# A change to a kernel

A Trainium2 kernel in raw Bass. Each change is traced through the code before it is run; then its result is given, and at the end why.

## The inputs

The reference program's inputs, by name, type and shape:

~~~text
x: float32 [8, 512, 512]
itok_B_0_15: int32 [8]
itok_B_34_63: int32 [8]
fside_Bx16xSxS_0: float32 [8, 16, 512, 512]
itok_B_0_7: int32 [8]
condB_dt: float32 [8]
mask_Bx1xSxS_bk0: bool [8, 1, 512, 512]
L0_cond_down_W: float32 [128, 512]
L0_cond_down_b: float32 [128]
L0_cond_up_W: float32 [512, 128]
L0_cond_up_b: float32 [512]
L0_cond_expert_W: float32 [16, 128, 128]
L0_cond_expert_b: float32 [16, 128]
L0_cond_domain_emb: float32 [16, 128]
L0_cond_ln_gamma: float32 [512]
L0_cond_ln_beta: float32 [512]
L1_cond_W_ada: float32 [512, 1024]
L1_cond_b_ada: float32 [1024]
L1_cond_Wq: float32 [512, 512]
L1_cond_bq: float32 [512]
L1_cond_Wk: float32 [512, 512]
L1_cond_bk: float32 [512]
L1_cond_Wv: float32 [512, 512]
L1_cond_bv: float32 [512]
L1_cond_Wo: float32 [512, 512]
L1_cond_bo: float32 [512]
L1_cond_W1: float32 [512, 2048]
L1_cond_b1: float32 [2048]
L1_cond_W2: float32 [2048, 512]
L1_cond_b2: float32 [512]
L1_cond_g2: float32 [512]
L1_cond_beta2: float32 [512]
L2_cond_Wi: float32 [8, 512, 2048]
L2_cond_bi: float32 [8, 2048]
L2_cond_Wo: float32 [8, 2048, 512]
L2_cond_bo: float32 [8, 512]
L2_cond_gamma: float32 [8, 512]
L2_cond_beta: float32 [8, 512]
L3_cond_A_grid: float32 [2, 512, 512]
L3_cond_B_grid: float32 [3, 512, 512]
~~~

## The kernel

This version passes the check below. Parts that the changes do not touch are left out, as marked.

~~~python
import math
from contextlib import ExitStack
import numpy as np
import concourse.bass as bass
from concourse import mybir
ALU = mybir.AluOpType
ACT = mybir.ActivationFunctionType
F32 = mybir.dt.float32
F16 = mybir.dt.float16
# ... lines 10 to 16 stand in the diff
T = S // P
C = D // P
NE0, A = 16, 128
H, HD = 16, 32
G = H // 4
FF = 2048
NF = FF // P
NE2 = 8
WS = 256.0
# ... lines 26 to 29 left out
class Banks:
    def __init__(self, order, unsignalled=()):
        self.uses = [0] * 8
        self.place = {}
        last = {bank: key for key, bank in order}
        self.first, seen = {}, set()
        for key, bank in order:
            self.first[key] = bank not in seen
            seen.add(bank)
            self.place[key] = (bank, self.uses[bank], last[bank])
            self.uses[bank] += key[0] not in unsignalled
            last[bank] = key
def rsqrt_steps(dve, link, v, y, a, seed_bits, v_bits, fused=True):
    link(dve.tensor_scalar(seed_bits, v_bits, -0.5, RSQRT_SEED, ALU.mult, ALU.add))
    for _ in range(3):
        link(dve.tensor_tensor(a, y, y, ALU.mult))
        if not fused:
            link(dve.tensor_tensor(a, a, v, ALU.mult))
            link(dve.tensor_scalar(a, a, -0.5, 1.5, ALU.mult, ALU.add))
            link(dve.tensor_tensor(y, a, y, ALU.mult))
            continue
# ... lines 51 to 103 stand in the diff
            return ctx.enter_context(nc.sbuf_tensor(name, shape, dt))
        def sem(name):
            return ctx.enter_context(nc.semaphore(name))
        wq, wk, wv, wo = ([sb(f"w{n}_{h}", [P, C, D], F16) for h in ("hi", "lo")] for n in "qkvo")
        wdown = [sb(f"wdown_{h}", [P, C, A], F16) for h in ("hi", "lo")]
        wup = [sb(f"wup_{h}", [P, D], F16) for h in ("hi", "lo")]
        wexp = [sb(f"wexp_{h}", [P, A], F16) for h in ("hi", "lo")]
        ident = sb("ident", [P, P], F32)
        ident_bf = sb("ident_bf", [P, P], BF16)
        down_b = sb("down_b", [P, 1], F32)
        bq, bk, bv = (sb(f"b{n}", [P, C], F32) for n in "qkv")
# ... lines 115 to 121 left out
        exp_raw = sb("exp_raw", [P, A], F32)
        exp_eff = sb("exp_eff", [P, A], F32)
        exp_vec = sb("exp_vec", [P, 2], F32)
        exp_bias = sb("exp_bias", [P, 1], F32)
# ... lines 126 to 155 stand in the diff
        freq = sb("freq", [P, 2], F32)
        ang = sb("ang", [P, C, B], F32)
        turns = sb("turns", [P, C, B], F32)
        emb = sb("emb", [P, C, B], F32)
        w_ada = bias[:, :, :, :].rearrange("p n t s -> p n (t s)")
        b_ada = x1[0:B, 0:2, :].rearrange("p t d -> p (t d)")
        rows = x1[0:B, 2:4, :].rearrange("p t d -> p (t d)")
# ... lines 163 to 168 left out
        psum = [ctx.enter_context(nc.psum_tensor(f"bank{i}", [P, S], F32)) for i in range(8)]
        full = [sem(f"bank{i}_full") for i in range(8)]
        raw_in = [sem(f"raw{i}_in") for i in range(2)]
# ... lines 172 to 180 left out
        bias_in = [sem(f"bias{i}_in") for i in range(NB)]
# ... lines 182 to 194 left out
        rows_ready = sem("ada_rows_ready")
        rows_out = sem("ada_rows_out")
        pool_chain = sem("pool_chain")
# ... lines 198 to 209 stand in the diff
        rstd_ready = sem("rstd_ready")
        gained = sem("gained")
        scaled0 = sem("scaled0")
        ln0_ready = sem("ln0_ready")
        scaled1 = sem("scaled1")
# ... lines 215 to 221 stand in the diff
        ctx_ready = sem("ctx_ready")
        ctx_hi = sem("ctx_hi")
        ctx_split = sem("ctx_split")
        x2_ready = sem("x2_ready")
        x2_out = sem("x2_out")
# ... lines 227 to 234 stand in the diff
            for s in BEGUN[name]:
                eng.sem_inc(s, 1)
# ... lines 237 to 244 stand in the diff
            bank, _, last = banks.place[key]
            signal, per, k = read_by(last)
            if last[0] == "S":
                k += last[1] * T
            if last[0] == "T":
                k += last[1] * T // 2
            pe.wait_ge(signal, base.get(signal, 0) + it * per + (0 if banks.first[key] else k + 1))
            return psum[bank]
        def arrived(eng, it, key):
            bank, before, _ = banks.place[key]
            eng.wait_ge(full[bank], it * banks.uses[bank] + before + 1)
            return psum[bank]
        def full_of(key):
            return full[banks.place[key][0]]
        FIRST = [("xT", c) for c in range(C)] + [("down",), ("expert",)] + [("up", t) for t in range(T)]
        FIRST += [("x1T", c) for c in range(C)]
        FIRST_BANK = {key: i if i < 6 else i - 6 for i, key in enumerate(FIRST)}
        def before_it(it):
            return 0 if it is None else it + 1
        def l0_tile(eng, it, key):
            if it is None:
                eng.wait_ge(first_full, FIRST.index(key) + 1)
                return psum[FIRST_BANK[key]]
            return arrived(eng, it, key)
        WEIGHTS = [("down_WT", wdown), ("up_WT", wup), ("Wq", wq), ("Wk", wk), ("Wv", wv), ("Wo", wo)]
# ... lines 270 to 276 stand in the diff
            n = tile.shape[-1] * (tile.shape[1] if len(tile.shape) == 3 else 1)
            v = raw[:, i % 2, :, :].rearrange("p t s -> p (t s)")[:, 0:n]
            return v.rearrange("p (c n) -> p c n", c=tile.shape[1]) if len(tile.shape) == 3 else v
        @block.sync
        def _(sp):
# ... lines 282 to 294 left out
            def load_weight(i):
# ... lines 296 to 298 left out
                src = a[name]
                if len(hi.shape) == 3 and name != "down_WT":
                    src = src.rearrange("(c p) n -> p c n", p=P)
                sp.dma_start(raw_view(i, hi), src).then_inc(raw_in[i % 2], 16)
# ... lines 303 to 306 left out
            load_expert(slice(0, 1))
            for dst, src in VECS:
                sp.dma_start(dst, src).then_inc(vec_in, 16)
# ... lines 310 to 315 left out
            sp.dma_start(ada_rows, rows).then_inc(rows_out, 16)
            sp.wait_ge(rows_out, 16)
            load_ada(0)
            load_weight(4)
            load_weight(5)
            with sp.Fori(0, B) as it:
# ... lines 322 to 329 stand in the diff
                sp.wait_ge(x1b_ready, it * T + T)
                sp.wait_ge(x1_hi, it * C + C)
                load_x(nxt)
                sp.wait_ge(x1_ready, it * T + T)
                load_expert(bass.ds(nxt, 1))
# ... lines 335 to 347 stand in the diff
        def _(pool):
            pool.memset(ident[:, :], 0.0).then_inc(ident_set, 1)
            pool.wait_ge(ident_set, 1)
            pool.affine_select(out=ident[:, :], in_=ident[:, :], compare_op=ALU.not_equal, fill=1.0, base=0,
                               pattern=[[-1, P]], channel_multiplier=1).then_inc(ident_set, 1)
            pool.wait_ge(ident_set, 2)
            pool.tensor_copy(ident_bf[:, :], ident[:, :]).then_inc(ident_set, 1)
# ... lines 355 to 360 left out
            def rstd_of_norm(base, q, which):
                def link(ins):
                    pool_link(base, ins)
                    pool.sem_inc(pool_carrier, 1)
                pool.wait_ge(stats_ready, q * (2 * T) + (which + 1) * T)
                pool.sem_inc(pool_carrier, 1)
# ... lines 367 to 376 left out
                l0_tile(pool, it, ("xT", C - 1))
# ... lines 378 to 400 left out
            with pool.Fori(0, B) as it:
                pool.wait_ge(x2_out, 1 + it * 64)
# ... lines 403 to 407 left out
        def _(pe):
            begin(pe, "tensor")
            pe.wait_ge(ident_set, 3)
            def three(out, w, x, first, last):
                pe.matmul(out, w[0], x[0], start=first, stop=False)
                pe.matmul(out, w[0], x[1], start=False, stop=False)
                return pe.matmul(out, w[1], x[0], start=False, stop=last)
            def transposes(bank, c):
                for t in range(T):
                    mm = pe.transpose(bank[:, t * P:(t + 1) * P], xin[:, t, c * P:(c + 1) * P], ident[:, :])
                return mm
            def l0_products(it, key):
                q = before_it(it)
                name, i = key[0], key[-1]
                bank = psum[FIRST_BANK[key]] if it is None else claim(pe, it, key)
                if name == "xT":
                    pe.wait_ge(x_in, q * 16 + 16)
                    mm = transposes(bank, i)
                if name == "x1T":
                    pe.wait_ge(x1_ready, q * T + T)
                    mm = transposes(bank, i)
                if name == "down":
                    pe.wait_ge(xT_split, q * C + C)
                    for c in range(C):
                        mm = three(bank[:, :], [w[:, c, :] for w in wdown], [x[:, c, :] for x in xT], c == 0, c == C - 1)
                if name == "expert":
                    pe.wait_ge(expert_ready, q + 1)
                    pe.wait_ge(g_split, q + 1)
                    mm = three(bank[:, :], [w[:, :] for w in wexp], hT, True, True)
                if name == "up":
                    pe.wait_ge(e_split, q + 1)
                    mm = three(bank[:, :], [x[:, i * P:(i + 1) * P] for x in hT], [w[:, :] for w in wup], True, True)
                mm.then_inc(first_full if it is None else full_of(key), 1)
# ... lines 441 to 446 left out
            for i in range(2):
                for c in range(C):
                    mm = pe.matmul(psum[6 + i][0:B, :], emb[:, c, :], w_ada[:, c, i * D:(i + 1) * D],
                                   start=(c == 0), stop=(c == C - 1))
                mm.then_inc(ada_full, 1)
# ... lines 452 to 454 left out
            with pe.Fori(0, B) as it:
                pe.wait_ge(x1T_split, it * C + C)
                for name, w in (("q", wq), ("k", wk)):
                    for m in range(C):
                        bank = claim(pe, it, (name, m))
                        for c in range(C):
                            mm = three(bank[:, :], [p[:, c, m * P:(m + 1) * P] for p in w],
                                       [x[:, c, :] for x in x1T], c == 0, c == C - 1)
                        mm.then_inc(full_of((name, m)), 1)
                for t in range(T):
                    if t == 2:
                        for c in range(C):
                            l0_products(it, ("xT", c))
                    bank = claim(pe, it, ("v", t))
                    for c in range(C):
                        mm = three(bank[:, :], [x[:, c, t * P:(t + 1) * P] for x in x1T],
                                   [p[:, c, :] for p in wv], c == 0, c == C - 1)
# ... lines 472 to 528 stand in the diff
            def l0_part(it, key):
                q = before_it(it)
                if key[0] == "xT":
                    bank = l0_tile(act, it, key)
                    act.activation(xT[0][:, key[1], :], bank[:, :], ACT.Copy).then_inc(x_hi, 1)
                if key[0] == "x1T":
                    bank = l0_tile(act, it, key)
                    act.activation(x1T[0][:, key[1], :], bank[:, :], ACT.Copy).then_inc(x1_hi, 1)
                if key[0] == "down":
                    bank = l0_tile(act, it, key)
                    act.activation(hid32[:, :], bank[:, :], ACT.Gelu, scale=1.0 / WS, bias=down_b[:, :])\
                        .then_inc(hid_ready, 1)
                if key[0] == "expert":
                    act.wait_ge(expert_ready, q + 1)
                    act.wait_ge(g_split, q + 1)
                    bank = l0_tile(act, it, key)
                    act.activation(hid32[:, :], bank[:, :], ACT.Identity, scale=1.0 / WS, bias=exp_bias[:, :])\
                        .then_inc(hid_ready, 1)
                if key[0] in ("scale0", "scale1"):
                    which, t = int(key[0] == "scale1"), key[1]
                    act.wait_ge(rstd_ready, q * 2 + which + 1)
                    act.activation(xin[:, t, :], xin[:, t, :], ACT.Identity, scale=rstd[:, t:t + 1],
                                   bias=shift[:, t:t + 1]).then_inc(scaled1 if which else scaled0, 1)
            def weight_hi(i):
                hi = WEIGHTS[i][1][0]
                act.wait_ge(raw_in[i % 2], 16 * (i // 2 + 1))
                act.activation(weight_view(hi), raw_view(i, hi), ACT.Copy, scale=WS).then_inc(weights_hi, 1)
# ... lines 556 to 562 left out
            for key in FIRST[:C + 2]:
                l0_part(None, key)
            weight_hi(2)
            weight_hi(3)
            for t in range(T):
                l0_part(None, ("scale0", t))
            for t in range(T):
                l0_part(None, ("scale1", t))
            weight_hi(4)
            weight_hi(5)
            act.wait_ge(weights_split, len(WEIGHTS))
# ... lines 574 to 589 stand in the diff
                            l0_part(it, ("xT", c))
# ... lines 591 to 621 stand in the diff
                    act.wait_ge(x2_ready, 1 + it * T + t + 1)
                    act.dma_start(x2_dram[it, t * P:(t + 1) * P, :], x1[:, t, :]).then_inc(x2_out, 16)
            act.wait_ge(x2_out, 1 + B * 64)
        @block.vector
        def _(dve):
            links = [0]
            def chained(base):
                def link(ins):
                    links[0] += 1
                    ins.then_inc(chain, 1)
                    dve.wait_ge(chain, base + links[0])
# ... lines 633 to 640 left out
            lo, k = ang[:, 0:2, :], turns[:, 0:2, :]
# ... lines 642 to 645 left out
            hi, over = ang[:, 2:4, :], turns[:, 2:4, :]
# ... lines 647 to 658 left out
            def weight_lo(i):
                hi, lo = WEIGHTS[i][1]
                dve.wait_ge(weights_hi, i + 1)
                dve.scalar_tensor_tensor(out=weight_view(lo), in0=raw_view(i, hi), scalar=WS, in1=weight_view(hi),
                                         op0=ALU.mult, op1=ALU.subtract).then_inc(weights_split, 1)
            def l0_part(link, it, part):
# ... lines 665 to 677 left out
                if name == "xT":
                    bank = psum[FIRST_BANK[part] if it is None else banks.place[part][0]]
                    dve.wait_ge(x_hi, q * C + i + 1)
                    dve.tensor_tensor(xT[1][:, i, :], bank[:, :], xT[0][:, i, :], ALU.subtract).then_inc(xT_split, 1)
                if name in ("g", "e"):
                    dve.wait_ge(hid_ready, q * 2 + (1 if name == "g" else 2))
                    link(dve.tensor_copy(hT[0], hid32[:, :]))
                    dve.tensor_tensor(hT[1], hid32[:, :], hT[0], ALU.subtract)\
                        .then_inc(g_split if name == "g" else e_split, 1)
                if name == "y":
                    bank = l0_tile(dve, it, ("up", i))
                    dve.wait_ge(xb_ready, q * T + i + 1)
                    dve.scalar_tensor_tensor(out=xin[:, i, :], in0=bank[:, :], scalar=1.0 / WS, in1=xin[:, i, :],
                                             op0=ALU.mult, op1=ALU.add).then_inc(y_ready, 1)
                if name in ("stats0", "stats1"):
                    dve.wait_ge(y_ready if name == "stats0" else ln0_ready, q * T + i + 1)
                    link(dve.bn_stats(stats[:, i, :], xin[:, i, :]))
                    dve.sem_inc(carrier, 1)
                    dve.bn_aggr(mv[:, i, :], stats[:, i, :]).then_inc(stats_ready, 1)
                if name == "x1T":
                    bank = psum[FIRST_BANK[part] if it is None else banks.place[part][0]]
                    dve.wait_ge(x1_hi, q * C + i + 1)
                    dve.tensor_tensor(x1T[1][:, i, :], bank[:, :], x1T[0][:, i, :], ALU.subtract).then_inc(x1T_split, 1)
# ... lines 701 to 709 left out
            for part in DVE_L0.values():
                l0_part(link, None, part)
                if part == ("stats0", T - 1):
# ... lines 713 to 717 left out
                    dve.tensor_scalar(rows[:, 0:D], rows[:, 0:D], 1.0, None, ALU.add).then_inc(rows_ready, 1)
                if part in (("stats0", T - 1), ("stats1", T - 1)):
                    which = int(part[0] == "stats1")
                    weight_lo(todo.pop(0))
                    if which:
                        dve.wait_ge(ada_in, 16)
                    for t in range(T):
                        dve.wait_ge((scaled0, scaled1)[which], t + 1)
                        dve.tensor_tensor(xin[:, t, :], xin[:, t, :], (ln_g[:, :], ada[:, 0, :])[which], ALU.mult)\
# ... lines 727 to 729 left out
            for c in range(C):
                l0_part(link, None, ("x1T", c))
            before = links[0]
# ... lines 733 to 792 stand in the diff
                    bank = arrived(dve, it, ("wo", t))
                    dve.wait_ge(x1b_ready, it * T + t + 1)
                    dve.scalar_tensor_tensor(out=x1[:, t, :], in0=bank[:, :], scalar=1.0 / WS, in1=x1[:, t, :],
                                             op0=ALU.mult, op1=ALU.add).then_inc(x2_ready, 1)
            assert links[0] == LINKS_A, [0, links[0]]
STEPS = 2 * NF
# ... lines 799 to 807 left out
def ffn_pass(nc, a, x2_dram, out):
    order, ring = [], 0
# ... lines 810 to 823 left out
    banks = Banks(order)
    with ExitStack() as ctx:
        def sb(name, shape, dt):
            return ctx.enter_context(nc.sbuf_tensor(name, shape, dt))
        def sem(name):
            return ctx.enter_context(nc.semaphore(name))
        w1 = [sb(f"w1_{h}", [P, C, FF], F16) for h in ("hi", "lo")]
        w2 = [sb(f"w2_{h}", [P, NF, D], F16) for h in ("hi", "lo")]
        wl = [sb(f"wl_{h}", [P, NW, 2 * D], F16) for h in ("hi", "lo")]
        raw = sb("raw2", [P, 2, 2 * D], F32)
        ident = sb("ident2", [P, P], F32)
# ... lines 835 to 845 left out
        xT = [sb(f"x3T_{h}", [P, C, S], F16) for h in ("hi", "lo")]
        g32 = sb("g32", [P, 2, S], F32)
        gT = [sb(f"g2T_{h}", [P, 4, S], F16) for h in ("hi", "lo")]
# ... lines 849 to 853 left out
        vsp = [sb(f"vsp_{h}", [P, T, D], F16) for h in ("hi", "lo")]
        msp = [sb(f"msp_{h}", [P, T, D], F16) for h in ("hi", "lo")]
# ... lines 856 to 862 left out
        psum = [ctx.enter_context(nc.psum_tensor(f"ffn_bank{i}", [P, S], F32)) for i in range(8)]
        full = [sem(f"ffn_bank{i}_full") for i in range(8)]
# ... lines 865 to 908 left out
        carrier = sem("ffn_wait_carrier")
        block = ctx.enter_context(nc.Block())
        BEGUN = {"vector": (sum_ready, chunk_split, y_done, r_ready, g_split),
                 "gpsimd": (beta_prod,), "scalar": (gelu_ready, out_ready, *out_stored)}
        base = {s: 1 for sems in BEGUN.values() for s in sems}
        base[h2T_split] = C
        def begin(eng, name):
            for s in BEGUN[name]:
                eng.sem_inc(s, 1)
        def claim(pe, it, key):
            bank, _, last = banks.place[key]
            k = last[1]
            signal, per = {"h2T": (h2T_split, C), "x3T": (x3T_split, C), "up": (gelu_ready, STEPS),
                           "L3": (sum_ready, T)}[last[0]]
            pe.wait_ge(signal, base.get(signal, 0) + it * per + (0 if banks.first[key] else k + 1))
            return psum[bank]
        def arrived(eng, it, key):
            bank, before, _ = banks.place[key]
            eng.wait_ge(full[bank], it * banks.uses[bank] + before + 1)
            return psum[bank]
        def full_of(key):
            return full[banks.place[key][0]]
# ... lines 931 to 936 left out
        for c in range(C):
            for half in range(2):
                cols = slice(half * 1024, (half + 1) * 1024)
                PIECES.append((a["W1"][c * P:(c + 1) * P, cols], w1[0][:, c, cols], w1[1][:, c, cols]))
        for k in range(0, NF, 2):
            src = a["W2"][k * P:(k + 2) * P, :].rearrange("(k p) n -> p k n", p=P)
            PIECES.append((src, w2[0][:, k:k + 2, :], w2[1][:, k:k + 2, :]))
        RAWS = [raw[:, 0, :], raw[:, 1, :]]
        RAWS += [v.rearrange("p k d -> p (k d)") for v in (prod[:, 0:2, :], prod[:, 2:4, :], tmp[:, :, :], outt[:, :, :])]
        NR = len(RAWS)
# ... lines 947 to 951 left out
        def stencil_load(sp, it, kind, t):
            rows = slice(t * P, (t + 1) * P)
            if kind == "alpha":
# ... lines 955 to 958 left out
                for i, g in enumerate((0, 2, 4)):
                    sp.dma_start(grid[:, i, :], a["grids"][g, rows, :]).then_inc(alpha_in, 16)
            else:
                into = grid
# ... lines 963 to 966 left out
                if after_loop(it):
                    into = x2n
                for i, g in enumerate((1, 3)):
                    sp.dma_start(into[:, i, :], a["grids"][g, rows, :]).then_inc(beta_in, 16)
        @block.sync
        def _(sp):
            sp.dma_start(idx[:, :], a["idx2"].rearrange("(o b) -> o b", o=1)).then_inc(idx_in, 16)
            sp.dma_start(x2n[:, :, :], x2_dram[0].rearrange("(t p) d -> p t d", p=P)).then_inc(x2_in, 16)
            for dst, src in COLS:
                sp.dma_start(dst, src).then_inc(vec_in, 16)
            sp.dma_start(dmat[:, :, :], a["dmat"]).then_inc(dmat_in, 16)
            sp.dma_start(halo_w[:, :], a["halo"]).then_inc(dmat_in, 16)
            for i, (src, _, _) in enumerate(PIECES):
                if i >= NR:
                    sp.wait_ge(w_split, i - NR + 1)
                sp.dma_start(piece_raw(i), src).then_inc(w_raw_in[i % NR], 16)
            sp.wait_ge(w_split, len(PIECES))
            sp.wait_ge(idx_clipped, 1)
            with sp.Fori(0, B) as it:
                e = sp.value_load(idx[0:1, bass.ds(it, 1)], min_val=0, max_val=NE2 - 1)
                def load_chunk(k):
                    sp.wait_ge(chunk_split, 1 + it * NF + max(0, k - 1))
                    sp.dma_start(raw[:, k % 2, :], a["W_l2"][e, k]).then_inc(chunk_in[k % 2], 16)
# ... lines 990 to 1027 left out
        def beta_products(pool, it, t):
            pool.wait_ge(beta_in, (it * T + t + 1) * 32)
            into, grids = (h2, x2n) if after_loop(it) else (prod, grid)
# ... lines 1031 to 1094 left out
            def three(out, w, x, first, last):
                pe.matmul(out, w[0], x[0], start=first, stop=False)
                pe.matmul(out, w[0], x[1], start=False, stop=False)
                return pe.matmul(out, w[1], x[0], start=False, stop=last)
# ... lines 1099 to 1233 left out
                def link(ins):
                    mark(ins)
                    dve.wait_ge(chain, base + links[0])
# ... lines 1237 to 1398 left out
def four_layers(nc, a, out):
    ada_rows = nc.dram_tensor("ada_rows", (B, 2 * D), F32).ap()
    x2 = nc.dram_tensor("x2_rows", (B, S, D), F32).ap()
# ... lines 1402 to 1423 left out
    half = D // 2
# ... lines 1425 to 1457 left out
~~~

## The check

Each version is built for the chip and then run in the instruction-level simulator with its race detector on. The run must end, and the outputs must be finite and agree with the reference within bounds. A version can fail by a data race, a semaphore race, a deadlock, NaN or inf, wrong values, a read of memory that it has not written, or a refusal by the build. The simulator fills memory that was never written with NaN and refuses most reads of bytes that still belong to an earlier tile.

## Change 1, to the kernel above

~~~diff
--- before.py
+++ after.py
@@ -10,7 +10,7 @@
 BF16 = mybir.dt.bfloat16
 I32 = mybir.dt.int32
 U8 = mybir.dt.uint8
-LINKS_A = 26
+LINKS_A = 18
 LINKS_B = 134
 P = 128
 B, S, D = 8, 512, 512
@@ -51,53 +51,42 @@
         link(dve.scalar_tensor_tensor(out=a, in0=a, scalar=-0.5, in1=v, op0=ALU.mult, op1=ALU.mult))
         link(dve.scalar_tensor_tensor(out=y, in0=a, scalar=1.5, in1=y, op0=ALU.add, op1=ALU.mult))
 HT = H * T
-LAG_T = 5
-LAG_PV = 3
-RING_H = 5
-SLOTS_ALL = HT + 11
-def pv_slot(g, kb):
-    return T * (4 * g + 3) + kb + LAG_T + LAG_PV
-def rinv_slot(g):
-    return 4 * T * (g + 1) + 2
-def groups_before(h):
-    return (h - RING_H) // 4 + 1 if h >= RING_H else 0
-def turn_slot(g):
-    return 4 * T * (g + 1) + 4
-def ctx_slot(g):
-    return pv_slot(g, T - 1) + 1
-PE_L0 = {4: ("expert",)} | {8 + 2 * t: ("up", t) for t in range(T)}
-ACT_L0 = {5: ("expert",)} | {31 + 2 * t: ("scale0", t) for t in range(T)} \
-    | {56 + 2 * t: ("scale1", t) for t in range(T)}
-DVE_L0 = {2: ("g",), 6: ("e",)} | {9 + 2 * t: ("y", t) for t in range(T)} \
-    | {19 + 2 * t: ("stats0", t) for t in range(T)} | {45 + 2 * t: ("stats1", t) for t in range(T)}
+NQ = G * T
+SLOTS_ALL = NQ + 4
+NR = 3
+def pv_parts(u):
+    return [(v, kb) for v in range(NQ // 2) for kb in range(T) if 2 * v + 3 + kb // 2 == u]
+UP_SLOTS = (2, 3, 4, 6)
+PE_L0 = {4: ("expert",)} | {4 * u: ("up", t) for t, u in enumerate(UP_SLOTS)}
+ACT_L0 = {4: ("expert",)} | {36 + 2 * t: ("scale0", t) for t in range(T)} \
+    | {57 + 2 * t: ("scale1", t) for t in range(T)}
+DVE_L0 = {2: ("g",), 6: ("e",)} | {4 * u + 1: ("y", t) for t, u in enumerate(UP_SLOTS)} \
+    | {26 + 2 * t: ("stats0", t) for t in range(T)} | {50 + 2 * t: ("stats1", t) for t in range(T)}
+def extras(table, u):
+    return [table[n] for n in range(T * u, T * u + T) if n in table]
 def attention_slots():
     order, ring = [], 0
-    for n in range(SLOTS_ALL):
-        if n < HT:
-            order.append((("S", n // T, n % T), n % 3))
-        if n in PE_L0:
-            order.append((PE_L0[n], 3 + ring % 3))
+    for u in range(SLOTS_ALL):
+        if u < NQ:
+            order += [(("S", u, i), i) for i in range(4)]
+        for v, kb in pv_parts(u):
+            if v % 2 == 0 and kb == 0:
+                order.append((("ctx", v // 2), 7))
+        keys = extras(PE_L0, u) + [("R", g) for g in range(G) if u == 4 * g + 5]
+        keys += [("T", u - 1, i) for i in range(4)] if 0 < u <= NQ else []
+        for key in keys:
+            order.append((key, 4 + ring % 3))
             ring += 1
-        if 0 <= n - LAG_T < HT:
-            m = n - LAG_T
-            order.append((("T", m // T, m % T), 3 + ring % 3))
-            ring += 1
-        for g in range(G):
-            if n == pv_slot(g, 0):
-                order.append((("ctx", g), 6 + g % 2))
-            if n == turn_slot(g):
-                order.append((("R", g), 3 + ring % 3))
-                ring += 1
     return order
 def attention_pass(nc, a, ada_rows, x2_dram):
-    order = [(("q", c), c) for c in range(C)]
-    order += [(("k", c), 4 + c) for c in range(C)]
-    order += [(("v", t), t) for t in range(2)]
-    order += [(("xT", c), 4 + c) for c in range(C)]
-    order += [(("v", t), t) for t in range(2, T)] + [(("down",), 4)]
+    order = [(("q", c), 4 + c) for c in range(C)]
+    order += [(("k", c), c) for c in range(C)]
+    order += [(("v", t), 4 + t) for t in range(2)]
+    order += [(("xT", c), c) for c in range(C)]
+    order += [(("v", t), 4 + t) for t in range(2, T)] + [(("down",), 4)]
     order += attention_slots()
-    order += [(("x1T", c), 3 + c) for c in range(C)]
-    order += [(("wo", t), (0, 1, 2, 7)[t]) for t in range(T)]
+    order += [(("x1T", c), 4 + c) for c in range(C)]
+    order += [(("wo", t), t) for t in range(T)]
     banks = Banks(order, ("ctx",))
     with ExitStack() as ctx:
         def sb(name, shape, dt):
@@ -126,30 +115,25 @@
         xin = sb("xin", [P, T, D], F32)
         x1 = sb("x1", [P, T, D], F32)
         xT = [sb(f"xT_{h}", [P, C, S], F16) for h in ("hi", "lo")]
-        q_st = sb("q_st", [P, H, S], F16)
-        k_st = sb("k_st", [P, H, S], F16)
+        q32 = sb("q32", [P, C, S], F32)
+        k32 = sb("k32", [P, C, S], F32)
         v32 = sb("v32", [P, T, D], F32)
         mask_raw = sb("mask_raw", [P, T, S], U8)
         mask_add = sb("mask_add", [P, T, S], BF16)
         NB = 4
         bias = sb("bias", [P, NB, 2, S], F32)
-        NT = 4
-        negs = sb("negs", [P, NT, S], F32)
-        nmax = sb("nmax", [P, 2, T], F32)
+        tiles = sb("tiles", [P, 4 * NR, S], F32)
+        nmax = sb("nmax", [P, 2, 4], F32)
         rsum = sb("rsum", [P, T, H], F32)
         rinv = sb("rinv", [P, T, 4], F32)
         rinv_x = sb("rinv_x", [P, T, P], F32)
         rinv_T = sb("rinv_T", [P, S], F32)
         ctx32 = sb("ctx32", [P, S], F32)
-        prob = sb("prob", [P, 2, T, S], F32)
-        pT = sb("pT", [P, RING_H, T, S], F32)
-        qT, kT = ([pT[:, w, 2 * h:2 * h + 2, :].rearrange("p t s -> p (t s)").bitcast(F16)
-                   .rearrange("p (c s) -> p c s", c=C) for h in range(2)] for w in range(2))
+        pT = sb("pT", [P, 2, 4, T, 2 * P], F32)
         hid32 = rinv_T
         hT = [ctx32[:, h * D // 2:(h + 1) * D // 2].bitcast(F16) for h in range(2)]
-        f32t = negs
-        raw = prob
-        x1T = [prob[:, 0, 2 * h:2 * h + 2, :].rearrange("p t s -> p (t s)").bitcast(F16)
+        raw = tiles[:, 0:8, :].rearrange("p (w t) s -> p w t s", w=2)
+        x1T = [tiles[:, 4 + 2 * h:6 + 2 * h, :].rearrange("p t s -> p (t s)").bitcast(F16)
                .rearrange("p (c s) -> p c s", c=C) for h in range(2)]
         steps_i = sb("steps_i", [P, B], I32)
         steps = sb("steps", [P, B], F32)
@@ -198,12 +182,11 @@
         pool_carrier = sem("pool_wait_carrier")
         xT_split = sem("xT_split")
         x1T_split = sem("x1T_split")
-        f32_ready = sem("f32_ready")
+        q32_ready = sem("q32_ready")
+        k32_ready = sem("k32_ready")
         g_split = sem("g_split")
         e_split = sem("e_split")
-        qk_split = sem("qk_split")
         v32_ready = sem("v32_ready")
-        qk_stacked = sem("qk_stacked")
         xb_ready = sem("xb_ready")
         y_ready = sem("y_ready")
         scored = sem("scored")
@@ -215,7 +198,7 @@
         x1_ready = sem("x1_ready")
         x1b_ready = sem("x1b_ready")
         prob_ready = sem("prob_ready")
-        pT_ready = [sem("pT_even_ready"), sem("pT_odd_ready")]
+        pT_ready = [sem("pT_even_ready_by_act"), sem("pT_odd_ready_by_dve")]
         pv_done = sem("pv_done")
         rinv_ready = sem("rinv_ready")
         rinv_T_ready = sem("rinv_T_ready")
@@ -227,8 +210,8 @@
         chain = sem("dve_chain")
         carrier = sem("wait_carrier")
         block = ctx.enter_context(nc.Block())
-        BEGUN = {"vector": (x2_ready, pT_ready[0], ctx_ready, scored, ctx_split),
-                 "scalar": (x2_out, prob_ready, pT_ready[1], v32_ready), "tensor": (pv_done,)}
+        BEGUN = {"vector": (x2_ready, pT_ready[1], ctx_ready, scored, ctx_split),
+                 "scalar": (x2_out, prob_ready, pT_ready[0], v32_ready), "tensor": (pv_done,)}
         base = {s: 1 for sems in BEGUN.values() for s in sems}
         base |= {xT_split: C, hid_ready: 2, y_ready: T, x1T_split: C}
         def begin(eng, name):
@@ -237,8 +220,8 @@
         def read_by(key):
             name, k = key[0], key[-1] if len(key) > 1 else 0
             return {"xT": (xT_split, C, k), "down": (hid_ready, 2, 0), "expert": (hid_ready, 2, 1),
-                    "up": (y_ready, T, k), "x1T": (x1T_split, C, k), "q": (f32_ready, 8, k),
-                    "k": (f32_ready, 8, 4 + k), "v": (v32_ready, T, k), "S": (scored, H * T, k),
+                    "up": (y_ready, T, k), "x1T": (x1T_split, C, k), "q": (q32_ready, C, k),
+                    "k": (k32_ready, C, k), "v": (v32_ready, T, k), "S": (scored, H * T, k),
                     "T": (pT_ready[k % 2], H * T // 2, k // 2), "R": (rinv_T_ready, G, k),
                     "ctx": (ctx_ready, G, k), "wo": (x2_ready, T, k)}[name]
         def claim(pe, it, key):
@@ -270,7 +253,6 @@
         VECS = [(down_b[:, :], a["down_b"]), (bq[:, :], a["bq"]), (bk[:, :], a["bk"]), (bv[:, :], a["bv"]),
                 (up_b[:, :], a["up_b"].partition_broadcast(P)), (ln_g[:, :], a["ln_g"].partition_broadcast(P)),
                 (ln_b[:, :], a["ln_b"].partition_broadcast(P)), (bo[:, :], a["bo"].partition_broadcast(P))]
-        SLOTS = [(0, 0, 0), (1, 1, 0), (2, 0, 1)]
         def weight_view(tile):
             return tile[:, :, :] if len(tile.shape) == 3 else tile[:, :]
         def raw_view(i, tile):
@@ -322,8 +304,8 @@
                 nxt = (it + 1) % B
                 def load_bias(n):
                     sp.wait_ge(scored, 1 + it * (T * H) + max(0, 2 * (n - NB) + 2))
-                    h, j = n // 2, n % 2
-                    src = a["bias"][it, h, j * 2 * P:(j + 1) * 2 * P, :].rearrange("(t p) s -> p t s", p=P)
+                    u, h = n // 2, 4 * (n // 8) + 2 * (n % 2)
+                    src = a["bias"][it, h:h + 2, (u % T) * P:(u % T + 1) * P, :].rearrange("h p s -> p h s")
                     sp.dma_start(bias[:, n % NB, :, :], src).then_inc(bias_in[n % NB], 16)
                 for n in range(NB):
                     load_bias(n)
@@ -335,13 +317,6 @@
                 load_ada(nxt)
                 sp.wait_ge(mask_ready, it * 1 + 1)
                 load_mask(nxt)
-                for which, (parts, stack) in enumerate(((qT, q_st), (kT, k_st))):
-                    sp.wait_ge(qk_split, it * 2 * C + (which + 1) * C)
-                    for i in range(4):
-                        for slot in SLOTS:
-                            sp.dma_start(
-                                stack[32 * slot[0]:32 * slot[0] + 32, :, :].rearrange("p (c i) s -> p i c s", i=4)[:, i],
-                                parts[slot[1 + which]][32 * i:32 * i + 32, :, :]).then_inc(qk_stacked, 16)
                 for n in range(NB, 2 * H):
                     load_bias(n)
         @block.gpsimd
@@ -472,57 +447,72 @@
                     mm.then_inc(full_of(("v", t)), 1)
                 l0_products(it, ("down",))
                 pe.wait_ge(mask_ready, it * 1 + 1)
-                pe.wait_ge(qk_stacked, it * 384 + 384)
-                for n in range(SLOTS_ALL):
-                    if n < HT:
-                        h, j = n // T, n % T
-                        bank = claim(pe, it, ("S", h, j))
+                pe.wait_ge(q32_ready, it * C + C)
+                pe.wait_ge(k32_ready, it * C + C)
+                def scores(u):
+                    g, j = u // T, u % T
+                    for i in range(4):
+                        bank = claim(pe, it, ("S", u, i))
                         pe.matmul(bank[:, :], ident_bf[:, :], mask_add[:, j, :], start=True, stop=False)
-                        pe.matmul(bank[:, :], q_st[0:96, h, j * P:(j + 1) * P], k_st[0:96, h, :],
-                                  start=False, stop=True).then_inc(full_of(("S", h, j)), 1)
-                    if n in PE_L0:
-                        l0_products(it, PE_L0[n])
-                    if 0 <= n - LAG_T < HT:
-                        h, j = (n - LAG_T) // T, (n - LAG_T) % T
-                        if j == 0:
-                            pe.wait_ge(prob_ready, 1 + it * HT + T * (h + 1))
-                        bank = claim(pe, it, ("T", h, j))
-                        for t in range(T):
-                            mm = pe.transpose(bank[:, t * P:(t + 1) * P], prob[:, h % 2, t, j * P:(j + 1) * P],
-                                              ident[:, :])
-                        mm.then_inc(full_of(("T", h, j)), 1)
+                    for i in range(4):
+                        rows = slice(HD * i, HD * i + HD)
+                        pe.matmul(psum[i][:, :], q32[rows, g, j * P:(j + 1) * P], k32[rows, g, :],
+                                  start=False, stop=True).then_inc(full[i], 1)
+                def values(v, kb):
+                    g = v // 2
+                    if kb == 0:
+                        if v % 2 == 0:
+                            claim(pe, it, ("ctx", g))
+                        pe.wait_ge(v32_ready, 1 + it * T + T)
+                        for half in range(2):
+                            pe.wait_ge(pT_ready[half], 1 + it * (HT // 2) + 4 * v + 4)
+                    cols = slice((v % 2) * 2 * P, (v % 2) * 2 * P + 2 * P)
+                    for i in range(4):
+                        h = 4 * g + i
+                        mm = pe.matmul(psum[7][HD * i:HD * i + HD, cols], v32[:, kb, h * HD:(h + 1) * HD],
+                                       pT[:, v % 2, i, kb, :], start=kb == 0, stop=kb == T - 1)
+                    if kb == T - 1:
+                        mm.then_inc(pv_done, 1)
+                def turn(u, i):
+                    pe.wait_ge(prob_ready, 1 + it * HT + 4 * u + i + 1)
+                    bank = claim(pe, it, ("T", u, i))
+                    for t in range(T):
+                        mm = pe.transpose(bank[:, t * P:(t + 1) * P], tiles[:, 4 * (u % NR) + i, t * P:(t + 1) * P],
+                                          ident[:, :])
+                    mm.then_inc(full_of(("T", u, i)), 1)
+                def out_products(c):
+                    pe.wait_ge(ctx_split, 1 + it * G + c + 1)
+                    for t in range(T):
+                        if c == 0:
+                            claim(pe, it, ("wo", t))
+                        mm = three(psum[t][:, :], [x[:, c, t * P:(t + 1) * P] for x in xT],
+                                   [p[:, c, :] for p in wo], c == 0, c == C - 1)
+                        if c == C - 1:
+                            mm.then_inc(full_of(("wo", t)), 1)
+                for u in range(SLOTS_ALL):
+                    if u < NQ:
+                        scores(u)
+                    for key in extras(PE_L0, u):
+                        l0_products(it, key)
+                    if u == NQ + 1:
+                        out_products(0)
+                        out_products(1)
                     for g in range(G):
-                        for kb in range(T):
-                            if n != pv_slot(g, kb):
-                                continue
-                            key = ("ctx", g)
-                            if kb == 0:
-                                claim(pe, it, key)
-                                pe.wait_ge(v32_ready, 1 + it * T + T)
-                            bank = psum[banks.place[key][0]]
-                            pe.wait_ge(pT_ready[kb % 2], 1 + it * (HT // 2) + 2 * (4 * g + 3) + kb // 2 + 1)
-                            for i in range(4):
-                                h = 4 * g + i
-                                mm = pe.matmul(bank[HD * i:HD * i + HD, :], v32[:, kb, h * HD:(h + 1) * HD],
-                                               pT[:, h % RING_H, kb, :], start=kb == 0, stop=kb == T - 1)
-                            if kb == T - 1:
-                                mm.then_inc(pv_done, 1)
-                        if n == turn_slot(g):
+                        if u == 4 * g + 5:
                             bank = claim(pe, it, ("R", g))
                             pe.wait_ge(rinv_ready, it * G + g + 1)
                             for t in range(T):
                                 mm = pe.transpose(bank[:, t * P:(t + 1) * P], rinv_x[:, t, :], ident[:, :])
                             mm.then_inc(full_of(("R", g)), 1)
+                    for v, kb in pv_parts(u):
+                        values(v, kb)
+                    if 0 < u <= NQ:
+                        for i in range(4):
+                            turn(u - 1, i)
+                out_products(2)
                 for c in range(C):
                     l0_products(it, ("x1T", c))
-                into = [claim(pe, it, ("wo", t)) for t in range(T)]
-                for c in range(C):
-                    pe.wait_ge(ctx_split, 1 + it * G + c + 1)
-                    for t in range(T):
-                        mm = three(into[t][:, :], [x[:, c, t * P:(t + 1) * P] for x in xT],
-                                   [p[:, c, :] for p in wo], c == 0, c == C - 1)
-                        if c == C - 1:
-                            mm.then_inc(full_of(("wo", t)), 1)
+                out_products(3)
         @block.scalar
         def _(act):
             begin(act, "scalar")
@@ -574,16 +564,10 @@
             for c in range(C):
                 l0_part(None, ("x1T", c))
             with act.Fori(0, B) as it:
-                def to_f32(n, key, scale, bias_ap):
-                    bank = arrived(act, it, key)
-                    if n >= 2:
-                        act.wait_ge(qk_split, it * 2 * C + n - 1)
-                    act.activation(f32t[:, n % 2, :], bank[:, :], ACT.Identity, scale=scale, bias=bias_ap)\
-                        .then_inc(f32_ready, 1)
                 for m in range(C):
-                    to_f32(m, ("q", m), 1.0 / (WS * math.sqrt(HD)), bq[:, m:m + 1])
-                for m in range(C):
-                    to_f32(C + m, ("k", m), 1.0 / WS, bk[:, m:m + 1])
+                    bank = arrived(act, it, ("q", m))
+                    act.activation(q32[:, m, :], bank[:, :], ACT.Identity, scale=1.0 / (WS * math.sqrt(HD)),
+                                   bias=bq[:, m:m + 1]).then_inc(q32_ready, 1)
                 for t in range(T):
                     if t == 2:
                         for c in range(C):
@@ -591,31 +575,34 @@
                     bank = arrived(act, it, ("v", t))
                     act.activation(v32[:, t, :], bank[:, :], ACT.Copy, scale=1.0 / WS).then_inc(v32_ready, 1)
                 l0_part(it, ("down",))
-                for n in range(SLOTS_ALL):
-                    if 0 <= n - LAG_T < HT:
-                        h, j = (n - LAG_T) // T, (n - LAG_T) % T
-                        if j % 2:
-                            bank = arrived(act, it, ("T", h, j))
-                            act.wait_ge(pv_done, 1 + it * G + groups_before(h))
-                            act.activation(pT[:, h % RING_H, j, :], bank[:, :], ACT.Copy).then_inc(pT_ready[1], 1)
-                    if n < HT:
-                        h, j = n // T, n % T
-                        act.wait_ge(scored, 1 + it * HT + n + 1)
-                        act.activation(prob[:, h % 2, j, :], negs[:, j % NT, :], ACT.Exp, scale=-1.0,
-                                       bias=nmax[:, h % 2, j:j + 1],
-                                       accum_out=rsum[:, j, h:h + 1]).then_inc(prob_ready, 1)
-                    if n in ACT_L0:
-                        l0_part(it, ACT_L0[n])
-                    for g in range(G):
-                        if n == turn_slot(g) + 1:
-                            bank = arrived(act, it, ("R", g))
-                            act.wait_ge(ctx_ready, 1 + it * G + g)
-                            act.wait_ge(e_split, it + 2)
-                            act.activation(rinv_T[:, :], bank[:, :], ACT.Copy).then_inc(rinv_T_ready, 1)
-                        if n == ctx_slot(g):
-                            act.wait_ge(ctx_ready, 1 + it * G + g + 1)
-                            act.activation(xT[0][:, g, :], ctx32[:, :], ACT.Identity, bias=bv[:, g:g + 1])\
-                                .then_inc(ctx_hi, 1)
+                def evacuate(u, i):
+                    bank = arrived(act, it, ("T", u, i))
+                    act.wait_ge(pv_done, 1 + it * (NQ // 2) + max(0, u // 2 - 1))
+                    act.activation(pT[:, (u // 2) % 2, i, :, (u % 2) * P:(u % 2 + 1) * P],
+                                   bank[:, :].rearrange("p (t q) -> p t q", t=T), ACT.Copy).then_inc(pT_ready[0], 1)
+                for u in range(SLOTS_ALL):
+                    for i in range(4):
+                        n = 4 * u + i
+                        if u < NQ:
+                            tile = tiles[:, 4 * (u % NR) + i, :]
+                            h, j = 4 * (u // T) + i, u % T
+                            act.wait_ge(scored, 1 + it * HT + n + 1)
+                            act.activation(tile, tile, ACT.Exp, scale=-1.0, bias=nmax[:, u % 2, i:i + 1],
+                                           accum_out=rsum[:, j, h:h + 1]).then_inc(prob_ready, 1)
+                        if i % 2 == 0 and 0 < u <= NQ:
+                            evacuate(u - 1, i)
+                        if n in ACT_L0:
+                            l0_part(it, ACT_L0[n])
+                        for g in range(G):
+                            if u == 4 * g + 7 and i == 0:
+                                act.wait_ge(ctx_ready, 1 + it * G + g + 1)
+                                act.activation(xT[0][:, g, :], ctx32[:, :], ACT.Identity, bias=bv[:, g:g + 1])\
+                                    .then_inc(ctx_hi, 1)
+                            if u == 4 * g + 5 and i == 1:
+                                bank = arrived(act, it, ("R", g))
+                                act.wait_ge(ctx_ready, 1 + it * G + g)
+                                act.wait_ge(e_split, it + 2)
+                                act.activation(rinv_T[:, :], bank[:, :], ACT.Copy).then_inc(rinv_T_ready, 1)
                 for c in range(C):
                     l0_part(it, ("x1T", c))
                 for t in range(T):
@@ -733,60 +720,55 @@
             with dve.Fori(0, B) as it:
                 links[0] = 0
                 link = chained(it * LINKS_A + before)
-                def split_f32(k, hi, lo, signal):
-                    dve.wait_ge(f32_ready, it * 8 + k + 1)
-                    src = f32t[:, k % 2, :]
-                    link(dve.tensor_copy(hi, src))
-                    dve.tensor_tensor(lo, src, hi, ALU.subtract).then_inc(signal, 1)
                 dve.wait_ge(mask_in, it * 16 + 16)
                 dve.tensor_scalar(mask_add[:, :, :], mask_raw[:, :, :], NEG, None, ALU.mult).then_inc(mask_ready, 1)
-                for m in range(C):
-                    split_f32(m, qT[0][:, m, :], qT[1][:, m, :], qk_split)
                 l0_part(link, it, ("expert_weights",))
                 for m in range(C):
-                    split_f32(C + m, kT[0][:, m, :], kT[1][:, m, :], qk_split)
+                    bank = arrived(dve, it, ("k", m))
+                    dve.tensor_scalar(k32[:, m, :], bank[:, :], 1.0 / WS, bk[:, m:m + 1], ALU.mult, ALU.add)\
+                        .then_inc(k32_ready, 1)
                 for c in range(C):
                     l0_part(link, it, ("xT", c))
-                for n in range(SLOTS_ALL):
+                for u in range(SLOTS_ALL):
+                    for i in range(4):
+                        n = 4 * u + i
+                        if u < NQ:
+                            half = n // 2
+                            bank = arrived(dve, it, ("S", u, i))
+                            if i % 2 == 0:
+                                dve.wait_ge(bias_in[half % NB], (it * (2 * H // NB) + half // NB + 1) * 16)
+                            dve.sem_inc(carrier, 1)
+                            dve.tensor_tensor_reduce(tiles[:, 4 * (u % NR) + i, :], bank[:, :], bias[:, half % NB, i % 2, :],
+                                                     -1.0, 3.0e38, ALU.add, ALU.min, nmax[:, u % 2, i:i + 1])\
+                                .then_inc(scored, 1)
+                        if n in DVE_L0:
+                            l0_part(link, it, DVE_L0[n])
+                    if 0 < u <= NQ:
+                        for i in (1, 3):
+                            bank = arrived(dve, it, ("T", u - 1, i))
+                            v = (u - 1) // 2
+                            dve.wait_ge(pv_done, 1 + it * (NQ // 2) + max(0, v - 1))
+                            dve.tensor_copy(pT[:, v % 2, i, :, ((u - 1) % 2) * P:((u - 1) % 2 + 1) * P],
+                                            bank[:, :].rearrange("p (t q) -> p t q", t=T)).then_inc(pT_ready[1], 1)
                     for g in range(G):
-                        if n == rinv_slot(g):
-                            dve.wait_ge(prob_ready, 1 + it * HT + 4 * T * (g + 1))
+                        if u == 4 * g + 4:
+                            dve.wait_ge(prob_ready, 1 + it * HT + 16 * (g + 1))
                             link(dve.reciprocal(rinv[:, :, :], rsum[:, :, 4 * g:4 * g + 4]))
                             dve.tensor_copy(rinv_x[:, :, :].rearrange("p t (i d) -> p t i d", d=HD),
                                             rinv[:, :, :].unsqueeze(3).to_broadcast([P, T, 4, HD]))\
                                 .then_inc(rinv_ready, 1)
-                        if n == ctx_slot(g):
-                            bank = psum[banks.place["ctx", g][0]]
-                            dve.wait_ge(pv_done, 1 + it * G + g + 1)
+                        if u == 4 * g + 6:
+                            dve.wait_ge(pv_done, 1 + it * (NQ // 2) + 2 * g + 2)
                             dve.wait_ge(rinv_T_ready, it * G + g + 1)
                             dve.wait_ge(ctx_split, 1 + it * G + g)
-                            dve.tensor_tensor(ctx32[:, :], bank[:, :], rinv_T[:, :], ALU.mult)\
+                            dve.tensor_tensor(ctx32[:, :], psum[7][:, :], rinv_T[:, :], ALU.mult)\
                                 .then_inc(ctx_ready, 1)
-                        if n == ctx_slot(g) + 1:
+                        if u == 4 * g + 7:
                             dve.wait_ge(ctx_hi, it * G + g + 1)
                             dve.wait_ge(ctx_ready, 1 + it * G + g + 1)
                             dve.scalar_tensor_tensor(out=xT[1][:, g, :], in0=ctx32[:, :], scalar=bv[:, g:g + 1],
                                                      in1=xT[0][:, g, :], op0=ALU.add, op1=ALU.subtract)\
                                 .then_inc(ctx_split, 1)
-                    if n < HT:
-                        h, j = n // T, n % T
-                        half = n // 2
-                        bank = arrived(dve, it, ("S", h, j))
-                        if j % 2 == 0:
-                            dve.wait_ge(bias_in[half % NB], (it * (2 * H // NB) + half // NB + 1) * 16)
-                        dve.wait_ge(prob_ready, 1 + it * HT + max(0, n - NT + 1))
-                        dve.sem_inc(carrier, 1)
-                        dve.tensor_tensor_reduce(negs[:, j % NT, :], bank[:, :], bias[:, half % NB, j % 2, :],
-                                                 -1.0, 3.0e38, ALU.add, ALU.min, nmax[:, h % 2, j:j + 1])\
-                            .then_inc(scored, 1)
-                    if n in DVE_L0:
-                        l0_part(link, it, DVE_L0[n])
-                    if 0 <= n - LAG_T < HT:
-                        h, j = (n - LAG_T) // T, (n - LAG_T) % T
-                        if j % 2 == 0:
-                            bank = arrived(dve, it, ("T", h, j))
-                            dve.wait_ge(pv_done, 1 + it * G + groups_before(h))
-                            dve.tensor_copy(pT[:, h % RING_H, j, :], bank[:, :]).then_inc(pT_ready[0], 1)
                 for c in range(C):
                     l0_part(link, it, ("x1T", c))
                 for t in range(T):
~~~

### Trace

**Step 1. Inventory.**
- Constants: `LINKS_A` 26→18; units `u` of four heads × one query block; `NQ`=16, `SLOTS_ALL`=20, `NR`=3.
- Tables: new `PE_L0`, `ACT_L0`, `DVE_L0`, `pv_parts`; S in banks 0–3, ring in 4–6, ctx in 7.
- Pass order: q 4–7, k 0–3, v 4–7, xT 0–3, down 4, x1T 4–7, wo 0–3.
- Buffers: `q32`, `k32`, `tiles` (12 slots), and `pT` of two buffers replace the stacks, `negs`, `prob` and the old `pT`; `raw` is tiles 0–7, `x1T` tiles 4–7.
- Semaphores: `q32_ready` and `k32_ready` replace three; `pT_ready[0]` moves to ACT, `[1]` to DVE.
- SP: bias order changes, stacking DMAs go.
- PE, ACT, DVE: loops rewritten per unit.

**Step 2. Space and names.** Removed per partition: stacks 32768, negs 8192, prob 16384, pT 40960 = 98304 bytes. Added: q32/k32 16384, tiles 24576, pT 32768 = 73728. The total shrinks. `ffn_pass` assigns its own `NR`, so the global one does not reach it.

**Step 3. Link count.** The removed `split_f32` linked eight times per iteration (q and k, four each). No link is added. 26−8=18, which agrees with the final assert.

**Step 4. Operands.** `q32[rows, g, ...]` and `k32[rows, g, :]` both start at partition 32i with K=32; the Trainium skill's page "TensorE: Matmul & The Clock Gate" allows row starts 0/32/64/96. Output is one 512-column fp32 bank. Head 4g+i is chunk g, partitions 32i, as the q/k products lay it out. Could row tiles meet in a bank? The four scores go to `psum[i]`, all different; the mask product in each bank is an earlier full-array matmul. That closes it. The k evacuation uses an immediate and a [P,1] fp32 pointer, PSUM to SBUF, on DVE.

**Step 5. Loop entry banks.** q c waits for the x1T reader, `x1T_split >= C+it*C`. k c waits `x2_ready >= 1+it*4`; at it=0 PE has already waited on all of x1T_split, after the preamble reads of banks 0–3. v0..v3 wait q32_ready counts 1..4. xT c waits `k32_ready >= it*4+c+1`. DVE does k before xT, so no cycle. down takes bank 4 after v0. S(0,i) waits `xT_split`, base 4.

**Step 6. Ring by hand.**
- u=1: expert 4, T(0,0..3) on 5,6,4,5. T(0,2) waits `hid_ready` from ACT's expert at n=4, after `evacuate(0,0)`, whose T(0,0) PE has issued. T(0,3) waits T(0,0), likewise freed. Does DVE's "e" at n=6 block? It needs only that ACT expert; its own T evacuations follow.
- u=2: up0 on 6 after T(0,1), freed by DVE at the end of u=1; T(1,*) on 4,5,6,4; T(1,2) waits y0, which DVE does at n=9 before any T of that step.
- u=3: up1 on 5 after T(1,1), released at the end of DVE's u=2.
- u=5: ring 20, R(0) on 6 after T(3,1), freed at u=4, before the reciprocal. T(4,2) waits `rinv_T_ready`; ACT copies R at i=1, before `evacuate(4,2)` at i=2.
- u=6: up3 on 5 after T(4,1).
- u=16: T(15,*), evacuated in the same step.
Counts: reader index is 2u+i//2 for T and 4u+i for S, matching the increments.

**Step 7. `tiles` reuse.** The `prob_ready` wait before the reduce is gone. Can DVE at u=3 overwrite slots 0–3 while read? S(3,i) is issued after turn(1) and hence turn(0); the same page states MATMULs complete in program order, and turn(0,i) waited for the exp. So `arrived(dve, it, ("S", u, i))` orders it. `nmax[:, u % 2, i]` at u was read by exp(u−2), which turn(u−2,i) waited for before scores(u). Exp in place is elementwise over identical slices.

**Step 8. Aliases.** x1T lies in slots 4–7. First score into them is u=1, whose bank is filled after all q, k, v products. At the end, unit 13 last used them; ACT writes after x1T's bank arrives, behind turn(13); DVE follows `x1_hi`. In the preamble raw half 1 holds weight 5, and ACT waits `weights_split, len(WEIGHTS)` before x1T.
hT lies in ctx32: up3 reads it at PE u=6, and DVE writes ctx32 at the end of u=6. Its y3 at n=25 waits for up3's bank first. rinv_T is written at u=5 after `e_split, it + 2`.

**Step 9. pT and PV.** Pair v runs at u=2v+3, 2v+4, waiting 4v+4 on each half: two per unit for 2v+2 units. T(2v+1) is evacuated at 2v+2. Writing pair v into buffer v%2 waits v−1 completions, exactly through v−2; that finishes at PE step 2v, before the first write at 2v+1. Last: v=7 at 17, 18. Next iteration starts behind 1+it·8.
Does `start` for odd v hurt the even columns? The page "PSUM — Partial Sum Buffer" says it clears bits, not data, over bank × quadrant; v's four kb products end before v+1 begins. Quadrants i are disjoint.

**Step 10. Context.** g=0: pv_done 2 at u=6, DVE multiplies, splits at u=7; ctx(1) claim at PE u=7 waits that multiply. g=3: reciprocal 16, R 17, multiply 18, split 19, all below 20. rinv_x is rewritten at 4g+8, after `rinv_T_ready` was waited at 4g+6. out_products(0), (1) at PE u=17 need splits from 7 and 11; (2) needs 15; (3) needs 19. wo banks 0–3 follow S(15,t) and stay apart from x1T's 4–7. xT is overwritten from u=7 on, long after down; the next xT follows the last wo products on PE.

**Step 11. LayerNorm slots.** y 9,13,17,25; stats0 26–32; scale0 36–42; stats1 50–56; scale1 57–63. Each waits only on earlier slots and on Pool. The omitted Pool and SP lines are not guessed at.

**Step 12. Bias.** n gives u=n//2, h=4(n//8)+2(n%2); n=31 gives u=15, h=14, block 3. DVE uses half=2u+i//2, index i%2: same data. Reuse waits `2*(n-NB)+2` scores, correct in the new order too. ACT, scoring and rsum all use head 4(u//T)+i.

**Step 13. Weighing.** No fault was found. The riskiest access is the score write into `tiles` without a `prob_ready` wait; `arrived(dve, it, ("S", u, i))`, behind PE's earlier turns, closes it. Residual doubt is a builder rule for fp32 row tiles or an unseen use of a removed name. The forecast is a pass.

Verdict before the run: it passes the check (chance of passing: 85 in 100).

### Result

The version passed the check. It also gave the right result on a Trainium2 chip.

## Why change 1 passed

A near version deadlocked:

~~~text
DeadlockException: Deadlock detected!
simulate(): machine quiescent with 7 timeline(s) still parked — deadlock:
  Core 0: DVE waits for ACT, ACT waits for PE, PE waits for DVE.
  The program has branches, so an instruction said to be still to come may never run.
  Core 0: DVE is stuck at I-3151 (TensorCopy, kernel.py:670): hid_ready (Sem130) is 3 and must be >= 4. ACT I-2310 (Activation, kernel.py:528) adds 1 on each pass of its loop, and ACT is stuck in that loop at I-2353; 1 more instruction would add to it.
[cut]
~~~

From that version to this one (the hunks that bear on the fault; 2 others are left out):

~~~diff
--- before.py
+++ after.py
@@ -72,7 +73,7 @@
             if v % 2 == 0 and kb == 0:
                 order.append((("ctx", v // 2), 7))
-        keys = [("T", u - 1, i) for i in range(4)] if 0 < u <= NQ else []
-        keys += [("R", g) for g in range(G) if u == 4 * g + 5]
-        for key in keys + extras(PE_L0, u):
+        keys = extras(PE_L0, u) + [("R", g) for g in range(G) if u == 4 * g + 5]
+        keys += [("T", u - 1, i) for i in range(4)] if 0 < u <= NQ else []
+        for key in keys:
             order.append((key, 4 + ring % 3))
             ring += 1
@@ -492,12 +493,9 @@
                     if u < NQ:
                         scores(u)
+                    for key in extras(PE_L0, u):
+                        l0_products(it, key)
                     if u == NQ + 1:
                         out_products(0)
                         out_products(1)
-                    for v, kb in pv_parts(u):
-                        values(v, kb)
-                    if 0 < u <= NQ:
-                        for i in range(4):
-                            turn(u - 1, i)
                     for g in range(G):
                         if u == 4 * g + 5:
@@ -507,6 +505,9 @@
                                 mm = pe.transpose(bank[:, t * P:(t + 1) * P], rinv_x[:, t, :], ident[:, :])
                             mm.then_inc(full_of(("R", g)), 1)
-                    for key in extras(PE_L0, u):
-                        l0_products(it, key)
+                    for v, kb in pv_parts(u):
+                        values(v, kb)
+                    if 0 < u <= NQ:
+                        for i in range(4):
+                            turn(u - 1, i)
                 out_products(2)
                 for c in range(C):
~~~

The riskiest place is unit `u == 1`, where a layer-0 product shares three ring banks with the transposes.

In the near version `keys` put the four T first: banks 4, 5, 6, 4, then expert on 5. PE's claim for expert then waits for the reader of T(0,1). DVE does that read only after its inner loop, which holds `6: ("e",)`. That part needs `hid_ready` 4: two from the preamble, one from down, one from ACT's expert activation. ACT waits for PE's expert product. The message shows exactly 3 against 4 and DVE to ACT to PE to DVE; that PE stood at the expert claim is likely, since its instruction is not named.

Here `keys = extras(PE_L0, u) + ...` gives expert bank 4, last read for down, and PE runs `l0_products(it, key)` before `turn`. The T go to 5, 6, 4, 5: T(0,2) waits for expert's reader on ACT, T(0,3) for T(0,0)'s reader on ACT. Neither needs a DVE read that lies behind `e`. The deciding rule is the code's: a claim must not need a read that its reader can reach only after waiting for something made from the claimed product.

The trace in hindsight. The forecast was right. Step 6 decided it: it ran the ring from `u=1`, found expert on bank 4, and asked whether DVE's `e` could block, closing that with ACT's expert. Recounted: 98304 bytes removed against 73728 added, 26−8=18 links, up0 on 6, up1 on 5, R(0) on 6, up3 on 5. Step 13 ranked the `tiles` rewrite above the ring order, though the near run broke on the ring; the closure of both holds. The pass settles the doubt about a builder rule for the fp32 row tiles and about unseen uses of removed names, and the chip run also gave the right result. Step 11 leaned on omitted Pool lines, and said so in its last sentence.

To carry over. When products of different stages share a PSUM ring in several in-order engine loops, work out each claim's previous occupant and check that its reader reaches that read before it waits for anything made from the new product.
